# A change to a kernel

A Trainium2 kernel in raw Bass. Each change is traced through the code before it is run; then its result is given, and at the end why.

## The inputs

From the reference program:

~~~python
kernel_name = 'mk_gnn_preln_d4_gnn_r8_5c631a'
~~~

The reference program's inputs, by name, type and shape:

~~~text
x: float32 [12500, 64]
src: int32 [200000]
dst: int32 [200000]
edge_attr_64: float32 [200000, 64]
edge_weight: float32 [200000]
edge_weight_n2: float32 [200000]
L0_gnn_msg_W1: float32 [192, 64]
L0_gnn_msg_b1: float32 [64]
L0_gnn_msg_W2: float32 [64, 64]
L0_gnn_msg_b2: float32 [64]
L0_gnn_upd_W1: float32 [128, 64]
L0_gnn_upd_b1: float32 [64]
L0_gnn_upd_W2: float32 [64, 64]
L0_gnn_upd_b2: float32 [64]
L1_gnn_W: float32 [64, 64]
L1_gnn_b: float32 [64]
L1_gnn_deg_coeff: float32 [2]
L1_gnn_coeff_param: float32 [3]
L1_gnn_scale_param: float32 [1]
L2_gnn_W1_l: float32 [64, 64]
L2_gnn_b1_l: float32 [64]
L2_gnn_W1_r: float32 [64, 64]
L2_gnn_W2_l: float32 [64, 64]
L2_gnn_b2_l: float32 [64]
L2_gnn_W2_r: float32 [64, 64]
L3_gnn_attn_w: float32 [128, 1]
L3_gnn_lin_w: float32 [64, 128]
L3_gnn_lin_b: float32 [64]
~~~

## The kernel

This version passes the check below. Parts that the changes do not touch are left out, as marked.

~~~python
from contextlib import ExitStack
import concourse.bass as bass
from concourse import mybir
P = 128
D = 64
TPC = 8
CE = P * TPC
U = 8
LEAD = 4
HOTS = 4
PARTS = 4
KEPT = (2, 6)
KRING = 4
GT = 10
NEG = -1.0e30
BIG = 1.0e30
TOP = 96
SB = 256
TG = 30
# ... lines 20 to 22 left out
JP = TG // 2
# ... lines 24 to 29 left out
AX = mybir.AxisListType.X
class Step:
    def __init__(self, sem):
        self.sem, self.before = sem, 0
    def at(self, g):
        return self.before + g + 1
def gnn_kernel(nc, a, out):
    N, E = a["x"].shape[0], a["src"].shape[0]
# ... lines 38 to 42 left out
    NPAD = NT * P
# ... lines 44 to 48 left out
    NGR = -(-E // GE)
    NSB = -(-N // SB)
    TWICE_G = NGR * GE - E
    assert NGR % 2 and NSB % 2 and NSB // 2 == 24 and E >= GE
    with ExitStack() as ctx:
# ... lines 54 to 59 left out
        msg_src = dram("msg_src", (NPAD, D))
# ... lines 61 to 70 left out
        soft = dram("soft", (NPAD, D + 2))
        kept_chunks = [c for c in range(C - 1) if c % U in KEPT]
        kept_rows = dram("kept_rows", (len(kept_chunks), P, TPC * D))
        soft_dst = dram("soft_dst", (NPAD, 1))
        X = sb("X", [P, NT, D])
        acc = sb("acc", [P, NPAD])
# ... lines 77 to 81 left out
        ident = sb("ident", [P, P])
# ... lines 83 to 85 left out
        small = sb("small", [P, 32])
# ... lines 87 to 117 left out
        ps = ctx.enter_context(nc.psum_tensor("ps", [P, 8, 512], F32))
# ... lines 119 to 122 left out
        def hold(eng):
            eng.sem_inc(s_held, 1)
# ... lines 125 to 219 left out
        SPAN, PB = 66, 7
        parts = [(b, PB * b, min(PB, GT - PB * b)) for b in range(-(-GT // PB))]
# ... lines 222 to 232 left out
        def products(pe, lhsT, k, w, place):
            m = w.shape[1]
            for b, t0, n in parts:
                for t in range(n):
                    lo = (t0 + t) * P
                    ins = pe.matmul(ps[:, place + b, t * SPAN:t * SPAN + m], lhsT[0:k, lo:lo + P], w, start=True, stop=True)
            return ins
        def phase(name, take, plan, rows):
            with ExitStack() as scratch:
# ... lines 242 to 250 left out
                rest = rN if take == "msg" else xc
# ... lines 252 to 297 left out
                    done(dve.tensor_tensor(tN[s][:], tN[s][:], group_of(keepN, g), ALU.add), "pre")
# ... lines 299 to 318 left out
                    done(dve.tensor_tensor(tN[s][:], tN[s][:], group_of(keepN, g), ALU.add), "pre")
# ... lines 320 to 347 left out
                    done(dve.tensor_tensor(rest[s][:], whole(s), piece(g, 0), ALU.subtract), "rest")
# ... lines 349 to 550 left out
        def edge_pass(name, stages, src_table, cols, bufs, programs, rows_user, oh_user="sums", win_user="pre",
                      last_stage="acc", win_table=None, wcols=0, edges=False, oht=F32, kept=(), paces=(), hots=HOTS, parts=False):
            with ExitStack() as scope:
# ... lines 554 to 590 left out
                with nc.Fori(0, rounds) as r:
                    def at(c, back=0):
                        return c + (1 + U - back)
# ... lines 594 to 611 left out
                    def wait_loads(eng, h, turn):
                        eng.wait_ge(loaded[h % 2], turn * (U // 2 * load_inc) + (h // 2 + 1 - U // 2) * load_inc)
                    K = dict(S=S, B=B, at=at, hots=hots, rows_user=rows_user, oh_user=oh_user, wait_gather=wait_gather, wait_loads=wait_loads, chunks=chunks)
                    def run(eng, key):
                        chunks(eng, *[(lag, lambda c, h, turn, last, f=f: f(K, eng, c, h, turn)) for lag, f in programs[key]])
                    def gather(eng, c, h, turn):
                        if h in kept:
                            return
                        eng.wait_ge(S[rows_user], at(c, U))
                        eng.wait_ge(S["idx"], at(c))
# ... lines 622 to 629 left out
                    def gather_tile(eng, h, j):
                        eng.indirect_dma_start(B["G"][h][:, j, :], None, src_table, bass.IndirectOffsetOnAxis(
                            ap=B["idx"][h][:, j:j + 1], axis=0)).then_inc(gathered[h], 16)
                    with nc.Block() as block:
                        if load_inc:
                            @block.sync
                            def _(sp):
                                def body(c, h, turn, last):
                                    b = h % 2
                                    if win_table is not None:
                                        first = sp.value_load(base_i[0:1, bass.ds(c, 1)], min_val=0, max_val=N)
                                        sp.wait_ge(S[win_user], at(c, 2))
                                        hold(sp)
                                        with nc.allow_non_contiguous_dma("a window's column"):
                                            sp.dma_start(B["win"][b][:], win_table[bass.ds(first, P), 0:wcols]).then_inc(loaded[b], 16)
                                    if edges:
                                        sp.wait_ge(S["edge_turned"], at(c, 2))
                                        hold(sp)
                                        lo = E - CE if last else c * CE
                                        rows = a["edge_attr_64"][bass.ds(lo, CE), :].rearrange("(p j) d -> p j d", j=TPC)
                                        sp.dma_start(B["edge"][b][:], rows).then_inc(loaded[b], 16)
                                def load_kept(c, h, turn, last):
                                    if h in kept:
                                        sp.wait_ge(S[rows_user], at(c, U))
                                        hold(sp)
                                        q = (turn + -1) * len(kept) + kept.index(h)
                                        sp.dma_start(B["G"][h][:].rearrange("p j d -> p (j d)"), kept_rows[bass.ds(q, 1)].rearrange("o p n -> p (o n)")).then_inc(kept_in[h], 16)
# ... lines 657 to 661 left out
                        def _(dve):
                            for s in S.values():
                                dve.sem_inc(s, U)
# ... lines 665 to 690 left out
        banks = lambda b: ps[:, b:b + 2, :].rearrange("p b q -> p (b q)").rearrange("p (j n) -> p j n", n=P)
        def one_hot(K, dve, c, h, turn):
            S, B, at, b = K["S"], K["B"], K["at"], h % 2
            dve.tensor_scalar(B["drel"][b][:], cols_of(dstf, c), base_bc[:, bass.ds(c, 1)], None, ALU.subtract).then_inc(S["drel"], 1)
            dve.wait_ge(S[K["oh_user"]], at(c, K["hots"]))
            dve.wait_ge(S["drel"], at(c))
            dve.tensor_tensor(B["OH"][h % K["hots"]][:], iota_all, wide(B["drel"][b][:], P), ALU.is_equal).then_inc(S["oh"], 1)
        def one_hot_pairs(K, dve, c, h, turn):
            S, B, at, b = K["S"], K["B"], K["at"], h % 2
            dve.tensor_scalar(B["drel"][b][:], cols_of(dstf, c), base_bc[:, bass.ds(c, 1)], None, ALU.subtract).then_inc(S["drel"], 1)
            dve.wait_ge(S["sums"], at(c, K["hots"]))
            dve.wait_ge(S["drel"], at(c))
            pairs = B["drel"][b][:].rearrange("p (a o t) -> p a o t", o=1, t=2).broadcast_to([P, TPC // 2, P, 2])
            dve.tensor_tensor(B["OH"][h % K["hots"]][:], B["iota2"][:], pairs, ALU.is_equal).then_inc(S["oh"], 1)
        def hot_of(K, h, j):
            return K["B"]["OH"][h % K["hots"]][:, j // 2, :, j % 2]
        turned_b = ps[:, 0, :].bitcast(BF16)
        def turn_pairs(K, pe, c, h, turn):
            S, B, at, b = K["S"], K["B"], K["at"], h % 2
            pe.wait_ge(S["oh"], at(c))
            pe.wait_ge(S["oht"], at(c, 1))
            hold(pe)
            for j in range(TPC):
                ins = pe.transpose(turned_b[:, j * P:(j + 1) * P], hot_of(K, h, j), ident_b[:])
            ins.then_inc(S["oh_turned"], 1)
        def sum_parts(K, pe, c, h, turn):
            S, B, at = K["S"], K["B"], K["at"]
            pe.wait_ge(S["mid"], at(c))
            pe.wait_ge(S["lo"], at(c))
            pe.wait_ge(S["acc"], at(c, 2))
            for j in range(TPC):
                for k in range(3):
                    ins = pe.matmul(ps[0:D + 1, 6 + h % 2, 0:P], B["M"][h % PARTS][:, j, k, :], hot_of(K, h, j),
                                    start=(j == 0 and k == 0), stop=(j == TPC - 1 and k == 2))
            ins.then_inc(S["sums"], 1)
        def part_act_mid(K, act, c, h, turn):
            S, B, at, b = K["S"], K["B"], K["at"], h % 2
            act.wait_ge(S["rest"], at(c))
            w = B["rest"][b].shape[2]
            act.activation(B["M"][h % PARTS][:, :, 1, 0:w], B["rest"][b][:], ACT.Copy).then_inc(S["mid"], 1)
        def part_dve_lo(K, dve, c, h, turn):
            S, B, at, b = K["S"], K["B"], K["at"], h % 2
            dve.wait_ge(S["mid"], at(c))
            w = B["rest"][b].shape[2]
            dve.tensor_tensor(B["M"][h % PARTS][:, :, 2, 0:w], B["rest"][b][:], B["M"][h % PARTS][:, :, 1, 0:w], ALU.subtract).then_inc(S["lo"], 1)
        def copy_indices(K, act, c, h, turn):
            S, B, at = K["S"], K["B"], K["at"]
            act.wait_ge(S[K["rows_user"]], at(c, U))
            hold(act)
            act.activation(B["idx"][h][:], cols_of(srci, c), ACT.Copy).then_inc(S["idx"], 1)
        def turn_one_hot(K, pe, c, h, turn):
            S, B, at, b = K["S"], K["B"], K["at"], h % 2
            pe.wait_ge(S["oh"], at(c))
            pe.wait_ge(S["oht"], at(c, 1))
            for j in range(TPC):
                ins = pe.transpose(banks(0)[:, j, :], B["OH"][h % K["hots"]][:, j, :], ident[:])
            ins.then_inc(S["oh_turned"], 1)
        def take_one_hot(K, act, c, h, turn, user):
            S, B, at, b = K["S"], K["B"], K["at"], h % 2
            act.wait_ge(S["oh_turned"], at(c))
            act.wait_ge(S[user], at(c, 2))
            act.activation(B["OHT"][b][:], banks(0), ACT.Copy).then_inc(S["oht"], 1)
        def sum_by_node(K, pe, rows, m, c, h):
            S, B, at = K["S"], K["B"], K["at"]
            pe.wait_ge(S["acc"], at(c, 2))
            for j in range(TPC):
                ins = pe.matmul(ps[0:m, 6 + h % 2, 0:P], rows(j), B["OH"][h % K["hots"]][:, j, :], start=(j == 0), stop=(j == TPC - 1))
            ins.then_inc(S["sums"], 1)
        def add_sums(K, dve, m, c, h):
            S, at = K["S"], K["at"]
            first = dve.value_load(base_i[0:1, bass.ds(c, 1)], min_val=0, max_val=N)
            dve.wait_ge(S["sums"], at(c))
            dve.wait_ge(S["acc"], at(c, 1))
            w = acc[0:m, bass.ds(first, P)]
            dve.tensor_tensor(w, w, ps[0:m, 6 + h % 2, 0:P], ALU.add).then_inc(S["acc"], 1)
        def msg_dve_split(K, dve, c, h, turn):
            S, B, at, b = K["S"], K["B"], K["at"], h % 2
            hi, mid, lo = (B["winp"][b][:, k * D:(k + 1) * D] for k in range(3))
            K["wait_loads"](dve, h, turn)
            dve.wait_ge(S["pre"], at(c, 2))
            dve.tensor_copy(hi, B["win"][b][:]).then_inc(S["wp_hi"], 1)
            dve.wait_ge(S["wp_hi"], at(c))
            dve.tensor_tensor(B["wrest"][b][:], B["win"][b][:], hi, ALU.subtract).then_inc(S["wp_rest"], 1)
            dve.wait_ge(S["wp_rest"], at(c))
            dve.tensor_copy(mid, B["wrest"][b][:]).then_inc(S["wp_mid"], 1)
            dve.wait_ge(S["wp_mid"], at(c))
            dve.tensor_tensor(lo, B["wrest"][b][:], mid, ALU.subtract).then_inc(S["wp_lo"], 1)
# ... lines 778 to 810 stand in the diff
            for q in range(TPC // 2):
                ins = pe.transpose(banks(2)[:, q, :], B["edge"][b][:, 2 * q:2 * q + 2, :].rearrange("p j d -> p (j d)"), ident[:])
            ins.then_inc(S["edge_turned"], 1)
        def msg_pe(K, pe, c, h, turn):
            S, B, at, b = K["S"], K["B"], K["at"], h % 2
            pe.wait_ge(S["edgeT"], at(c))
            pe.wait_ge(S["oht"], at(c))
            pe.wait_ge(S["wp_lo"], at(c))
            pe.wait_ge(S["summed"], at(c, 2))
            for q in range(TPC // 2):
                pe.matmul(ps[:, 4 + b, 2 * q * D:(2 * q + 2) * D], B["edgeT"][b][:, q, :], w_edge[:], start=True, stop=False)
                for j in (2 * q, 2 * q + 1):
                    for k in range(3):
# ... lines 824 to 829 stand in the diff
            with ExitStack() as scope:
                def buf(n, shape, dt=F32):
                    return scope.enter_context(nc.sbuf_tensor("g_" + n, shape, dt))
                src_i, dst_i = buf("src_i", [P, NGR, TG], I32), buf("dst_i", [P, NGR, TG], I32)
                src, dst, blk, part, ew, ew2, soft_p = (buf(n, [P, NGR, TG]) for n in ("src", "dst", "blk", "part", "ew", "ew2", "softplus"))
                recs = buf("recs", [P, NGR, KF, TG], BF16)
                lo_hi, ends, lim = buf("lo_hi", [P, 2, NGR]), buf("ends", [NGR, 2]), buf("lim", [P, NT // 2])
                hi = buf("hi", [P, NGR])
                in_, made, cut, turned, saved, plus, weighed = (scope.enter_context(nc.semaphore("g_" + n))
                                                          for n in ("in", "made", "cut", "turned", "saved", "plus", "weighed"))
                with nc.Block() as block:
# ... lines 841 to 857 left out
                    def _(dve):
                        dve.wait_ge(in_, 128)
                        dve.tensor_scalar(ew2[:], ew2[:], coef[:, 0:1], coef[:, 1:2], ALU.mult, ALU.add)
                        dve.drain()
                        dve.scalar_tensor_tensor(soft_p[:], ew2[:], -1.0, ew2[:], ALU.mult, ALU.min).then_inc(plus, 1)
# ... lines 863 to 865 left out
                        dve.tensor_scalar(part[:], src[:], 1.0 / SB, 0.5 / SB - 0.5, ALU.mult, ALU.add).then_inc(made, 1)
                        dve.wait_ge(made, 3)
                        dve.tensor_scalar(blk[:], part[:], ROUND, ROUND, ALU.add, ALU.subtract).then_inc(made, 1)
                        dve.wait_ge(cut, 2)
                        dve.scalar_tensor_tensor(part[:], blk[:], -float(SB), src[:], ALU.mult, ALU.add)
# ... lines 871 to 874 left out
                        dve.tensor_reduce(lo_hi[:, 0, :], dst[:], AX, ALU.min)
                        dve.tensor_reduce(lo_hi[:, 1, :], dst[:], AX, ALU.max).then_inc(made, 1)
# ... lines 877 to 880 left out
                        dve.tensor_tensor(ew[:], ew[:], ew2[:], ALU.mult)
                        dve.drain()
                        dve.tensor_tensor(ew[:], ew[:], part[:], ALU.mult).then_inc(weighed, 1)
# ... lines 884 to 886 left out
                        dve.tensor_tensor(ew[:], ew[:], recs[:, :, 2, :], ALU.subtract)
# ... lines 888 to 890 left out
                        dve.tensor_tensor(recs[:, :, 4, :], ew[:], recs[:, :, 3, :], ALU.subtract).then_inc(weighed, 1)
                        dve.wait_ge(turned, 1)
                        dve.tensor_reduce(ends[:, 0:1], ps[0:NGR, 0, 0:P], AX, ALU.min)
                        dve.tensor_reduce(ends[:, 1:2], ps[0:NGR, 1, 0:P], AX, ALU.max).then_inc(made, 1)
# ... lines 895 to 897 left out
                        dve.tensor_copy(hi[:], ps[:, 3, 0:NGR])
                        dve.tensor_scalar(lim[:], iota_f[:, 0:NT // 2], float(SB), None, ALU.mult)
# ... lines 900 to 910 left out
                    def _(act):
# ... lines 912 to 914 left out
                        act.activation(soft_p[:], soft_p[:], ACT.Ln, bias=small[:, 1:2]).then_inc(plus, 1)
# ... lines 916 to 934 left out
        def gather_kept(pool):
# ... lines 936 to 951 left out
            pool.memset(acc[:, 0:KRING * TPC * D], 0.0).then_inc(s_acc0, 1)
            pool.inc_swdge_sem(gathered[0:KRING], [n * (16 * TPC) for n in count], mode="sub")
        def build_slots(name, groups, depth, final):
            with ExitStack() as scope:
# ... lines 956 to 959 left out
                left = [scope.enter_context(nc.semaphore(f"{name}_left{k}")) for k in range(depth)]
# ... lines 961 to 964 left out
                oh, carry, totS = buf("oh", [P, JP, NSB, 2], BF16), buf("carry", [TG, JP, NSB, 2], BF16), buf("totS", [TG, NSB, 2], BF16)
# ... lines 966 to 968 left out
                cols, ids, rows = buf("cols", [P, 2, NSB]), buf("ids", [P, 2 * NSB], BF16), buf("rows", [2 * NSB, P], BF16)
# ... lines 970 to 973 left out
                def at(g, back=0):
                    return g + (1 + depth - back)
# ... lines 976 to 993 left out
                def sp_body(sp, g, b, turn):
                    sp.wait_ge(S["fields"], at(g, depth))
                    hold(sp)
                    sp.dma_start(recb[b][:].rearrange("p k j -> p (k j)"), rec_b[bass.ds(g, 1)].rearrange("o p n -> p (o n)")).then_inc(loaded[b], 16)
                    sp.dma_start(recf[b][:], rec_f[bass.ds(g, 1)].rearrange("o p n -> p (o n)")).then_inc(loaded[b], 16)
                def sp_store(sp, g, b, turn):
                    sp.wait_ge(S["rows"], at(g))
                    sp.wait_ge(S["base"], at(g))
                    hold(sp)
                    sp.dma_start(srow[bass.ds(g, 1)].rearrange("o (s n) -> (o s) n", n=P), rows[b][0:NSB, :]).then_inc(left[b], 16)
                    sp.dma_start(pair_rows[:, 0, bass.ds(g * P, P)], rows[b][0:NSB, :]).then_inc(left[b], 16)
                    sp.dma_start(pair_rows[:, 1, bass.ds(g * P, P)], rows[b][NSB:2 * NSB, :]).then_inc(left[b], 16)
                    sp.dma_start(dcol[bass.ds(g, 1)].rearrange("o p n -> p (o n)"), cols[b][:, 0, :]).then_inc(left[b], 16)
                    sp.dma_start(bcol[:, bass.ds(g * NSB, NSB)], cols[b][:, 1, :]).then_inc(left[b], 16)
                def dve_body(dve, g, b, turn):
                    dve.wait_ge(S["cnt"], at(g, depth))
                    dve.wait_ge(loaded[b], (turn + 1) * 32)
                    dve.tensor_tensor(oh[b][:], iota_s[:], over_s(recb[b][:, 0, :], NSB), ALU.is_equal).then_inc(S["oh"], 1)
                    dve.tensor_scalar(dlo[b][:], recf[b][:], gbase[:, bass.ds(g, 1)], -1.0, ALU.subtract, ALU.subtract).then_inc(S["dlo"], 1)
                    dve.tensor_scalar(t[b][:, 0, :], recf[b][:], gbase[:, bass.ds(g, 1)], SB / 2 - 0.5, ALU.subtract, ALU.subtract).then_inc(S["off"], 1)
                    dve.wait_ge(S["routed"], at(g, depth))
                    dve.wait_ge(S["oh"], at(g))
# ... lines 1016 to 1019 left out
                    dve.tensor_tensor(carry[b][:], over_j(totS[b][:]), over_s(before_j[:], NSB), ALU.mult).then_inc(S["carry"], 1)
# ... lines 1021 to 1024 left out
                    dve.tensor_tensor(t[b][:, 1, :], t[b][:, 0, :], t[b][:, 0, :], ALU.mult).then_inc(S["inside"], 1)
                    dve.wait_ge(S["cnt"], at(g))
                    dve.tensor_tensor(flat(prod[b][:]).rearrange("p (k n) -> p k n", n=NB), ps[:, 1:4, 0:NB], flat(oh[b][:]).rearrange("p (k n) -> p k n", n=NB),
                                      ALU.mult).then_inc(S["prod"], 1)
                    dve.tensor_tensor(cmax[:], cmax[:], ps[:, 7, 256:256 + NSB], ALU.max).then_inc(S["most"], 1)
                    dve.wait_ge(S["prod"], at(g))
                    dve.tensor_reduce(t[b][:, 2, :].rearrange("p (a t) -> p a t", t=2), prod[b][:].rearrange("p a s t -> p a t s"), AX, ALU.add).then_inc(S["rank"], 1)
                    dve.wait_ge(S["rank"], at(g))
                    dve.tensor_scalar(t[b][:, 3, :], t[b][:, 2, :], gstate[:, 2:3], -1.0, ALU.subtract, ALU.subtract).then_inc(S["late"], 1)
# ... lines 1034 to 1187 left out
        STEPS, BATCH, RING = NSB // 2 + 1, 5, 5
# ... lines 1189 to 1192 left out
        def att_slots():
            with ExitStack() as scope:
# ... lines 1195 to 1205 left out
                with nc.Fori(0, rounds) as r:
                    with ExitStack() as inner:
# ... lines 1208 to 1211 left out
                        RW = 2 * PC * P
                        rows = [left[:, k * (RW // 2):(k + 1) * (RW // 2)].bitcast(BF16).rearrange("p (f n) -> p f n", f=2) for k in range(2)]
# ... lines 1214 to 1221 left out
                        def sp_load(sp, i, s):
# ... lines 1223 to 1226 left out
                            if isinstance(i, int) and i == 0 and s < QS:
                                for g in range(q * PC, q * PC + m):
                                    first = sp.value_load(gbase_i[0:1, g:g + 1], min_val=0, max_val=N)
# ... lines 1230 to 1278 left out
                            dve.tensor_tensor(v, v, Vp[s % 4][:, 0:m, 0:D], ALU.subtract).then_inc(S["rest"], 1)
# ... lines 1280 to 1282 left out
                            dve.tensor_tensor(Vp[s % 4][:, 0:m, 2 * D:3 * D], V[s % 4][:, 0:m, :], Vp[s % 4][:, 0:m, D:2 * D], ALU.subtract).then_inc(S["lo"], 1)
# ... lines 1284 to 1293 left out
                        def dve_weight(dve, i, s):
# ... lines 1295 to 1309 left out
                            dve.scalar_tensor_tensor(t[:, 5, 0:m], t[:, 3, 0:m], 0.0, mine[:, 1, :], ALU.min, ALU.mult).then_inc(S["neg"], 1)
# ... lines 1311 to 1314 left out
                        def dve_add(dve, i, s):
# ... lines 1316 to 1318 left out
                            dve.wait_ge(S["summed"], n + 1)
                            dve.tensor_reduce(red[:], ps[:, 4 + s // QS, 0:6 * D].rearrange("p (h k d) -> p h d k", h=2, d=D), AX, ALU.add).then_inc(S["red"], 1)
# ... lines 1321 to 1355 left out
                        def pe_sum(pe, i, s):
                            b, q, n, m = place(i, s)
                            pe.wait_ge(S["lo"], n + 1)
# ... lines 1359 to 1366 left out
                            ins.then_inc(S["summed"], 1)
# ... lines 1368 to 1392 left out
        def slot_sums(name):
            with ExitStack() as scope:
                S = {n: scope.enter_context(nc.semaphore(f"{name}_{n}")) for n in "ohT ohd gathered taken summed red turned added".split()}
# ... lines 1396 to 1404 left out
                with nc.Fori(0, rounds) as r:
                    with ExitStack() as inner:
                        def buf(n, shape, dt=F32, k=2):
                            return [inner.enter_context(nc.sbuf_tensor(f"{name}_{n}{i}", shape, dt)) for i in range(k)]
                        rows, ohT = buf("rows", [P, 2 * BATCH * P], BF16, RING), buf("ohT", [P, 2, 2 * BATCH * P], BF16)
                        cols, ohd = buf("cols", [P, NSB]), buf("ohd", [P, 2, SB], BF16, RING)
                        G, red = buf("G", [P, 2, 3 * D], BF16, RING), buf("red", [P, 2, D])
# ... lines 1412 to 1414 left out
                        def sp_load(sp, i, s):
                            g, q, n, m = place(i, s)
                            if q == 0:
                                need(sp, S["ohd"], n - STEPS)
                                hold(sp)
                                sp.dma_start(cols[s // STEPS][:], dcol[bass.ds(g, 1)].rearrange("o p n -> p (o n)")).then_inc(cols_in[s // STEPS], 16)
                            if q % BATCH == 0:
# ... lines 1422 to 1424 left out
                                sp.dma_start(rows[ring][:, 0:w], srow[bass.ds(g, 1), 2 * q * P:2 * q * P + w].broadcast_to([P, w])).then_inc(rows_in[ring], 16)
# ... lines 1426 to 1440 left out
                        def dve_reduce(dve, i, s):
# ... lines 1442 to 1445 left out
                            dve.wait_ge(S["summed"], n + 1)
                            view = ps[:, 5 + s // STEPS, 0:6 * D].rearrange("p (h k d) -> p h d k", h=2, d=D)
                            dve.tensor_reduce(red[s // STEPS][:], view, AX, ALU.add).then_inc(S["red"], 1)
                        def dve_add(dve, i, s):
# ... lines 1450 to 1452 left out
                            first = dve.value_load(gbase_i[0:1, bass.ds(g, 1)], min_val=0, max_val=N)
                            dve.wait_ge(S["turned"], g + 1)
                            need(dve, S["added"], g)
                            w = acc[0:D, bass.ds(first, SB)]
                            dve.tensor_tensor(w, w, ps[0:D, 7, 0:SB], ALU.add).then_inc(S["added"], 1)
                        def act_take(act, i, s):
                            g, q, n, m = place(i, s)
                            act.wait_ge(S["gathered"], n + 1)
                            need(act, S["summed"], n - RING + 1)
                            act.activation(G[s % RING][:, 0:m, :], ps[:, s % RING, 0:m * 3 * D].rearrange("p (c n) -> p c n", c=m), ACT.Copy).then_inc(S["taken"], 1)
# ... lines 1463 to 1474 left out
                        def pe_sum(pe, i, s):
# ... lines 1476 to 1480 left out
                            for c in range(m):
                                for half in range(2):
                                    ins = pe.matmul(ps[:, 5 + s // STEPS, half * 3 * D:(half + 1) * 3 * D], ohd[s % RING][:, c, half * P:(half + 1) * P], G[s % RING][:, c, :],
                                                    start=(q == 0 and c == 0 and half == 0), stop=(q == STEPS - 1 and c == m - 1), skip_group_check=True)
                            ins.then_inc(S["summed"], 1)
                        def pe_turn(pe, i, s):
# ... lines 1487 to 1491 left out
                            hold(pe)
                            for half in range(2):
                                ins = pe.transpose(ps[0:D, 7, half * P:(half + 1) * P], red[s // STEPS][:, half, :], ident[:])
                            ins.then_inc(S["turned"], 1)
                        with nc.Block() as block:
                            @block.sync
                            def _(sp):
                                with nc.allow_non_contiguous_dma("rows for every partition"):
# ... lines 1500 to 1506 left out
                            def _(act):
                                flow(act, (0, act_take))
                            @block.tensor
                            def _(pe):
                                flow(pe, (0, pe_gather), (2, pe_sum), (16, pe_turn))
                        with nc.Block() as block:
                            @block.sync
                            def _(sp):
                                for s in [*S.values(), *rows_in, *cols_in, s_held]:
                                    sp.sem_clear(s)
                    build_slots(name + "_next", rebuild, 1, False)
        def soft_act_prep(K, act, c, h, turn):
# ... lines 1519 to 1527 stand in the diff
            act.activation(B["Q"][b][:, 0:TOP], B["q"][b][:, 7:8].broadcast_to([P, TOP]), ACT.Exp).then_inc(S["ratio"], 1)
        def soft_act_ex(K, act, c, h, turn):
            S, B, at, b = K["S"], K["B"], K["at"], h % 2
            act.wait_ge(S["e4"], at(c))
# ... lines 1532 to 1542 stand in the diff
            K["wait_gather"](pe, h, turn)
            pe.wait_ge(S["top"], at(c, 1))
            for j in range(TPC):
                pe.transpose(banks(2)[:, j, :], B["G"][h][:, j, D + 1:D + 2].broadcast_to([P, P]), ident[:])
            pe.wait_ge(S["mrow"], at(c))
            pe.wait_ge(S["top_row"], at(c, 1))
            pe.matmul(ps[:, 5, 2 * P:2 * P + 1], B["mrow"][b][:], small[0:1, 1:2], start=True, stop=True).then_inc(S["old"], 1)
# ... lines 1550 to 1560 stand in the diff
            dve.wait_ge(S["top_row"], at(c, 1))
            dve.wait_ge(S["old"], at(c, 2))
            hold(dve)
            dve.tensor_copy(B["mrow"][b][:], acc[TOP:TOP + 1, bass.ds(first, P)]).then_inc(S["mrow"], 1)
        def soft_dve_top(K, dve, c, h, turn):
            S, B, at, b = K["S"], K["B"], K["at"], h % 2
            q, em, t_dst = B["q"][b], B["em"][b], B["win"][b]
            dve.wait_ge(S["old"], at(c))
            dve.wait_ge(S["oht"], at(c))
            hold(dve)
            dve.tensor_tensor_reduce(B["junk"][0][:], two_banks(2), B["pen"][b].rearrange("p j n -> p (j n)"), 1.0, NEG, ALU.add, ALU.max,
                                     q[:, 2:3]).then_inc(S["top"], 1)
            dve.tensor_copy(q[:, 0:1], ps[:, 5, 2 * P:2 * P + 1])
            dve.wait_ge(S["top"], at(c))
            dve.tensor_tensor(q[:, 1:2], ps[:, 5, 2 * P:2 * P + 1], q[:, 2:3], ALU.max).then_inc(S["new"], 1)
            K["wait_loads"](dve, h, turn)
            dve.wait_ge(S["new"], at(c))
            dve.wait_ge(S["rows"], at(c, 2))
            dve.tensor_copy(B["Q"][b][:, TOP:TOP + 1], q[:, 1:2])
            dve.tensor_scalar(q[:, 3:5], q[:, 0:2], t_dst[:, 0:1], None, ALU.add).then_inc(S["u"], 1)
# ... lines 1581 to 1596 stand in the diff
            dve.wait_ge(S["e2"], at(c))
            dve.tensor_tensor(e[:, 2], e[:, 1], sp2[:, 1], ALU.subtract).then_inc(S["e3"], 1)
            dve.wait_ge(S["e3"], at(c))
            dve.tensor_scalar(e[:, 3], e[:, 2], 0.0, None, ALU.min).then_inc(S["e4"], 1)
# ... lines 1601 to 1615 stand in the diff
        def soft_dve_row(K, dve, c, h, turn):
            S, B, at, b = K["S"], K["B"], K["at"], h % 2
# ... lines 1618 to 1624 stand in the diff
                              "p": [(1, "own"), (1, "src"), (0, "turned"), (1, "dst")]},
              [(msg_src, "rowsrc", D, "src_row", 1), (msg_dst, "tN", D, "dst_row", 1)])
        work = acc[:, 4 * C * TPC:]
        lo_hi = work[:, 0:2 * C].rearrange("p (k c) -> p k c", k=2)
        hi_bc = work[:, 2 * C:3 * C]
        lim = work[:, 3 * C:3 * C + NT]
        s_kept = sem("dst_kept")
        c_v, c_a, c_p = sem("setup_dve"), sem("setup_act"), sem("setup_pe")
        setup_end = 4 * C * TPC + 3 * C + NT
        with nc.Block() as block:
            @block.gpsimd
            def _(pool):
                pool.memset(acc[:, setup_end:NPAD], 0.0).then_inc(s_acc0, 1)
# ... lines 1638 to 1643 left out
            def _(dve):
# ... lines 1645 to 1647 left out
                dve.tensor_reduce(lo_hi[:, 0, :], dstf[:], AX, ALU.min).then_inc(c_v, 1)
                dve.tensor_reduce(lo_hi[:, 1, :], dstf[:], AX, ALU.max).then_inc(c_v, 1)
                dve.tensor_copy(coef[:, 6:7], coef[:, 5:6]).then_inc(c_v, 1)
                dve.wait_ge(c_v, 4)
                dve.scalar_tensor_tensor(coef[:, 7:8], coef[:, 6:7], -1.0, coef[:, 6:7], ALU.mult, ALU.min).then_inc(c_v, 1)
                dve.tensor_reduce(coef[:, 8:9], coef[:, 2:5], AX, ALU.max).then_inc(c_v, 1)
                dve.wait_ge(c_v, 6)
                dve.tensor_scalar(coef[:, 2:5], coef[:, 2:5], coef[:, 8:9], None, ALU.subtract).then_inc(c_v, 1)
                dve.wait_ge(c_a, 3)
                dve.scalar_tensor_tensor(coef[:, 6:7], coef[:, 6:7], 0.0, coef[:, 7:8], ALU.max, ALU.add).then_inc(c_v, 1)
                dve.tensor_reduce(coef[:, 8:9], coef[:, 10:13], AX, ALU.add).then_inc(c_v, 1)
# ... lines 1659 to 1661 left out
                dve.tensor_scalar(coef[:, 10:13], coef[:, 10:13], coef[:, 9:10], coef[:, 6:7], ALU.mult, ALU.mult).then_inc(c_v, 1)
# ... lines 1663 to 1665 left out
                for k in range(4):
                    dve.tensor_reduce(small[0:HALF, 2 + k:3 + k], ps[0:HALF, k, 0:P], AX,
# ... lines 1668 to 1677 left out
                dve.tensor_tensor(hi_bc, hi_bc, base_bc[:], ALU.subtract).then_inc(c_v, 1)
# ... lines 1679 to 1681 left out
                dve.tensor_reduce(small[:, 6:7], hi_bc, AX, ALU.max).then_inc(c_v, 1)
                dve.tensor_scalar(lim, iota_f[:, 0:NT], float(P), None, ALU.mult).then_inc(c_v, 1)
                dve.wait_ge(c_v, 28)
                dve.tensor_scalar(lim, lim, small[:, 6:7], None, ALU.is_le).then_inc(c_v, 1)
                dve.wait_ge(c_v, 29)
                dve.tensor_reduce(small[:, 7:8], lim, AX, ALU.add).then_inc(c_v, 1)
                dve.wait_ge(c_v, 30)
                dve.tensor_copy(rounds_i[:], small[0:1, 7:8]).then_inc(c_v, 1)
                dve.wait_ge(c_v, 31)
            @block.scalar
            def _(act):
# ... lines 1693 to 1696 left out
                act.activation(coef[:, 7:8], coef[:, 7:8], ACT.Ln, bias=small[:, 1:2]).then_inc(c_a, 1)
            @block.tensor
            def _(pe):
                pe.wait_ge(c_v, 3)
                for k in range(4):
                    pe.transpose(ps[0:HALF, k, 0:P], lo_hi[:, k // 2, (k % 2) * HALF:(k % 2 + 1) * HALF], ident[:])
                pe.transpose(ps[0:D, 4, 0:D + 1], w_msg2[:], ident[0:D + 1, 0:D + 1])
                pe.transpose(ps[0:D, 5, 0:D], w_lin[:, 0:D], ident[0:D, 0:D])
                pe.transpose(ps[0:D, 6, 0:D], w_lin[:, D:2 * D], ident[0:D, 0:D]).then_inc(c_p, 1)
                pe.wait_ge(c_v, 19)
                for k in range(4):
                    pe.matmul(ps[:, k, 0:HALF], bc(small[0:HALF, 2 + k:3 + k], [HALF, P]), ident[0:HALF, 0:HALF],
                              start=True, stop=True)
                pe.matmul(ps[0:D + 1, 7, 0:D], w_msg2T[:], w_upd1[:], start=True, stop=True).then_inc(c_p, 1)
# ... lines 1711 to 1725 stand in the diff
        phase("after_msg", "msg", {"v": [(4, "rest"), (2, "xc"), (1, "z"), (2, "var"), (2, "h"), (3, "wh"), (1, "x_msg"), (3, "norm2"), (4, "lo")],
                                   "a": [(2, "square"), (2, "std"), (0, "sums"), (2, "hT"), (1, "zT"), (4, "mid"), (3, "wh_square"), (3, "norm"), (3, "hi")],
                                   "p": [(1, "mean"), (2, "turned"), (1, "z_turned"), (3, "own"), (1, "upd")]},
              [(att, "T", 3 * (D + 1), "pieces", 4)])
        att_slots()
        phase("after_att", "prop", {"v": [(1, "xc"), (1, "var"), (2, "rest"), (2, "own"), (1, "h"), (2, "lo")],
                                    "a": [(1, "square"), (1, "std"), (2, "mid"), (1, "hi"), (1, "hT")],
                                    "p": [(2, "own"), (1, "turned")]},
              [])
        slot_sums("sage1")
        phase("after_sage1", "sage1", {"v": [(1, "mean"), (2, "rest"), (2, "own"), (2, "lo")], "a": [(0, "sums"), (1, "hi"), (2, "mid"), (1, "hT")],
# ... lines 1737 to 1743 left out
        with nc.Block() as block:
            @block.sync
            def _(sp):
                sp.dma_start(dstf[:].rearrange("p c j -> p (c j)"), dst_kept[:]).then_inc(again, 16)
                sp.dma_start(srci[:, 0:C - 1, :], by_edge(a["src"], 0, C - 1)).then_inc(again, 16)
                sp.dma_start(srci[:, C - 1:C, :], by_edge(a["src"], E - CE, 1)).then_inc(again, 16)
                sp.wait_ge(again, 48)
        phase("after_sage2", "sage2", {"v": [(1, "mean"), (2, "xc"), (2, "var"), (3, "scores"), (2, "h")],
# ... lines 1752 to 1766 stand in the diff
        with nc.Block() as block:
            @block.sync
            def _(sp):
                sp.dma_start(out[0:FULL * P].rearrange("(t p) d -> p t d", p=P), X[:, 0:FULL, :]).then_inc(s_out, 16)
                sp.dma_start(out[FULL * P:N], X[0:TAIL, FULL, :]).then_inc(s_out, 16)
                sp.wait_ge(s_out, 32)
def kernel(**inputs):
    import numpy as _np
# ... lines 1775 to 1787 left out
~~~

## The check

Each version is built for the chip and then run in the instruction-level simulator with its race detector on. The run must end, and the outputs must be finite and agree with the reference within bounds. A version can fail by a data race, a semaphore race, a deadlock, NaN or inf, wrong values, a read of memory that it has not written, or a refusal by the build. The simulator fills memory that was never written with NaN and refuses most reads of bytes that still belong to an earlier tile. The race detector takes semaphore waits and drains, with what follows from them, as order. Queue order serves between TensorE's matmuls and transposes, except in the row-tile case below; on another engine it does not order a compute instruction's write after an earlier compute instruction's read, whatever the distance. It also counts as data races, when nothing orders them, two engines on one PSUM bank and 32-partition quadrant, reads included; two matmuls from different row tiles of one tiling mode into one bank and quadrant; and two Pool instructions in which different Q7 cores both read or both write the same 16 partitions, the cores being counted from each operand's start partition. A wait on an engine's compute instruction covers its earlier compute instructions. Most reads of SBUF or PSUM bytes last written under another tensor's name are refused, padding included.

## Change 1, to the kernel above

~~~diff
--- before.py
+++ after.py
@@ -778,33 +778,23 @@
         def msg_dve(K, dve, c, h, turn):
             S, B, at, b = K["S"], K["B"], K["at"], h % 2
             dve.wait_ge(S["pre"], at(c))
-            dve.wait_ge(S["rest"], at(c, 2))
+            dve.wait_ge(S["sums"], at(c, 2))
             K["wait_gather"](dve, h, turn)
-            dve.tensor_tensor(B["msg"][b][:], ps[:, 4 + b, :].rearrange("p (j d) -> p j d", d=D), B["G"][h][:], ALU.add).then_inc(S["summed"], 1)
+            dve.tensor_tensor(B["msg"][b][:, :, 0:D], ps[:, 4 + b, :].rearrange("p (j d) -> p j d", d=D), B["G"][h][:], ALU.add).then_inc(S["summed"], 1)
         def msg_dve_add(K, dve, c, h, turn):
             add_sums(K, dve, D + 1, c, h)
         def msg_act_prep(K, act, c, h, turn):
-            S, B, at, b = K["S"], K["B"], K["at"], h % 2
-            act.wait_ge(S["oh_turned"], at(c))
-            act.wait_ge(S["pre"], at(c, 2))
-            hold(act)
-            act.activation(B["OHT"][b][:], turned_b.rearrange("p (j n) -> p j n", n=P), ACT.Copy).then_inc(S["oht"], 1)
+            take_one_hot(K, act, c, h, turn, "pre")
+            S, B, at, b = K["S"], K["B"], K["at"], h % 2
             act.wait_ge(S["edge_turned"], at(c))
             act.activation(B["edgeT"][b][:], banks(2)[:, 0:TPC // 2, :], ACT.Copy).then_inc(S["edgeT"], 1)
-        def msg_act_hi(K, act, c, h, turn):
+        def msg_act(K, act, c, h, turn):
             S, B, at, b = K["S"], K["B"], K["at"], h % 2
             act.wait_ge(S["summed"], at(c))
-            act.wait_ge(S["sums"], at(c, PARTS))
-            hold(act)
-            act.activation(B["M"][h % PARTS][:, :, 0, 0:D], B["msg"][b][:], ACT.Relu).then_inc(S["hi"], 1)
-        def msg_dve_rest(K, dve, c, h, turn):
-            S, B, at, b = K["S"], K["B"], K["at"], h % 2
-            dve.wait_ge(S["hi"], at(c))
-            dve.wait_ge(S["lo"], at(c, 2))
-            dve.scalar_tensor_tensor(B["rest"][b][:], B["msg"][b][:], 0.0, B["M"][h % PARTS][:, :, 0, 0:D], ALU.max, ALU.subtract).then_inc(S["rest"], 1)
+            act.activation(B["msg"][b][:, :, 0:D], B["msg"][b][:, :, 0:D], ACT.Relu).then_inc(S["msg"], 1)
         def msg_pe_prep(K, pe, c, h, turn):
             S, B, at, b = K["S"], K["B"], K["at"], h % 2
-            turn_pairs(K, pe, c, h, turn)
+            turn_one_hot(K, pe, c, h, turn)
             K["wait_loads"](pe, h, turn)
             pe.wait_ge(S["edgeT"], at(c, 1))
             hold(pe)
@@ -824,6 +814,10 @@
                         ins = pe.matmul(ps[:, 4 + b, j * D:(j + 1) * D], B["OHT"][b][:, j, :], B["winp"][b][:, k * D:(k + 1) * D],
                                         start=False, stop=(k == 2 and j % 2 == 1))
             ins.then_inc(S["pre"], 1)
+        def msg_pe_sum(K, pe, c, h, turn):
+            S, B, at, b = K["S"], K["B"], K["at"], h % 2
+            pe.wait_ge(S["msg"], at(c))
+            sum_by_node(K, pe, lambda j: B["msg"][b][:, j, :], D + 1, c, h)
         def by_group(v, lo, n):
             return v[lo:lo + n * GE].rearrange("(g p j) -> p g j", p=P, j=TG)
         def group_setup():
@@ -1519,9 +1513,11 @@
             S, B, at, b = K["S"], K["B"], K["at"], h % 2
             act.wait_ge(S["oh_turned"], at(c))
             act.wait_ge(S["top"], at(c, 2))
-            act.activation(B["pen"][b][:], banks(0), ACT.Identity, bias=small[:, 8:9], scale=BIG)
+            hold(act)
+            act.activation(B["pen"][b][:], turned_b.rearrange("p (j n) -> p j n", n=P), ACT.Identity, bias=small[:, 8:9], scale=BIG)
             act.wait_ge(S["spread"], at(c, 2))
-            act.activation(B["OHT"][b][:], banks(0), ACT.Copy).then_inc(S["oht"], 1)
+            hold(act)
+            act.activation(B["OHT"][b][:], turned_b.rearrange("p (j n) -> p j n", n=P), ACT.Copy).then_inc(S["oht"], 1)
         def soft_act_ratio(K, act, c, h, turn):
             S, B, at, b = K["S"], K["B"], K["at"], h % 2
             act.wait_ge(S["em"], at(c))
@@ -1532,11 +1528,11 @@
             act.activation(B["e"][b][:, 4], B["e"][b][:, 3], ACT.Exp).then_inc(S["ex"], 1)
         def soft_pe_spread(K, pe, c, h, turn):
             S, B, at, b = K["S"], K["B"], K["at"], h % 2
-            pe.wait_ge(S["em"], at(c))
             pe.wait_ge(S["oht"], at(c))
-            pe.wait_ge(S["e3"], at(c, 1))
+            pe.wait_ge(S["both"], at(c, 1))
+            pe.wait_ge(S["em_lo"], at(c))
             for j in range(TPC):
-                ins = pe.matmul(ps[:, 4, 2 * j:2 * j + 2], B["OHT"][b][:, j, :], B["em"][b][:], start=True, stop=True)
+                ins = pe.matmul(ps[:, 4, 6 * j:6 * j + 6], B["OHT"][b][:, j, :], B["emp"][b][:].rearrange("p k t -> p (k t)"), start=True, stop=True)
             ins.then_inc(S["spread"], 1)
         def soft_pe_scores(K, pe, c, h, turn):
             S, B, at, b = K["S"], K["B"], K["at"], h % 2
@@ -1550,11 +1546,9 @@
         def soft_pe_rows(K, pe, c, h, turn):
             S, B, at, b = K["S"], K["B"], K["at"], h % 2
             pe.wait_ge(S["ratio"], at(c))
-            pe.wait_ge(S["scaled"], at(c, 2))
-            pe.matmul(ps[0:TOP + 1, 5, b * P:(b + 1) * P], B["Q"][b][:], ident[:], start=True, stop=True).then_inc(S["rows"], 1)
-        def soft_pe_sum(K, pe, c, h, turn):
-            pe.wait_ge(K["S"]["msg"], K["at"](c))
-            sum_by_node(K, pe, lambda j: K["B"]["msg"][h % 2][:, j, :], D + 1, c, h)
+            pe.wait_ge(S["scaled"], at(c, 4))
+            pe.wait_ge(S["top_row"], at(c, 4))
+            pe.matmul(ps[0:TOP + 1, 1, h % 4 * P:(h % 4 + 1) * P], B["Q"][b][:], ident[:], start=True, stop=True).then_inc(S["rows"], 1)
         def soft_dve_old(K, dve, c, h, turn):
             S, B, at, b = K["S"], K["B"], K["at"], h % 2
             first = dve.value_load(base_i[0:1, bass.ds(c, 1)], min_val=0, max_val=N)
@@ -1581,16 +1575,31 @@
             dve.wait_ge(S["u"], at(c))
             dve.scalar_tensor_tensor(q[:, 5:7], q[:, 3:5], 0.01, q[:, 3:5], ALU.mult, ALU.max).then_inc(S["l"], 1)
             dve.wait_ge(S["l"], at(c))
-            dve.wait_ge(S["spread"], at(c, 2))
+            dve.wait_ge(S["em_lo"], at(c, 2))
             dve.tensor_tensor(q[:, 7:8], q[:, 5:6], q[:, 6:7], ALU.subtract)
             dve.tensor_copy(em[:, 0:1], t_dst[:, 0:1])
             dve.tensor_copy(em[:, 1:2], q[:, 6:7]).then_inc(S["em"], 1)
+        def soft_dve_split(K, dve, c, h, turn):
+            S, B, at, b = K["S"], K["B"], K["at"], h % 2
+            em, emr, emp = B["em"][b], B["emr"][b], B["emp"][b]
+            dve.wait_ge(S["em"], at(c))
+            dve.wait_ge(S["spread"], at(c, 2))
+            dve.tensor_copy(emp[:, 0], em[:]).then_inc(S["em_hi"], 1)
+            dve.wait_ge(S["em_hi"], at(c))
+            dve.tensor_tensor(emr[:], em[:], emp[:, 0], ALU.subtract).then_inc(S["em_rest"], 1)
+            dve.wait_ge(S["em_rest"], at(c))
+            dve.tensor_copy(emp[:, 1], emr[:]).then_inc(S["em_mid"], 1)
+            dve.wait_ge(S["em_mid"], at(c))
+            dve.tensor_tensor(emp[:, 2], emr[:], emp[:, 1], ALU.subtract).then_inc(S["em_lo"], 1)
         def soft_dve_score(K, dve, c, h, turn):
             S, B, at, b = K["S"], K["B"], K["at"], h % 2
             e, G = B["e"][b], B["G"][h]
-            sp2 = ps[:, 4, 0:2 * TPC].rearrange("p (j k) -> p k j", k=2)
+            sp2 = B["both"][b][:].rearrange("p j t -> p t j")
             K["wait_gather"](dve, h, turn)
             dve.wait_ge(S["spread"], at(c))
+            dve.wait_ge(S["e3"], at(c, 2))
+            dve.tensor_reduce(B["both"][b][:], ps[:, 4, 0:6 * TPC].rearrange("p (j k t) -> p j t k", k=3, t=2), AX, ALU.add).then_inc(S["both"], 1)
+            dve.wait_ge(S["both"], at(c))
             dve.tensor_tensor(e[:, 0], G[:, :, D + 1], sp2[:, 0], ALU.add).then_inc(S["e1"], 1)
             dve.wait_ge(S["e1"], at(c))
             dve.scalar_tensor_tensor(e[:, 1], e[:, 0], 0.01, e[:, 0], ALU.mult, ALU.max).then_inc(S["e2"], 1)
@@ -1601,15 +1610,25 @@
         def soft_dve_msg(K, dve, c, h, turn):
             S, B, at, b = K["S"], K["B"], K["at"], h % 2
             dve.wait_ge(S["ex"], at(c))
-            dve.wait_ge(S["sums"], at(c, 2))
+            dve.wait_ge(S["rest"], at(c, 2))
             dve.tensor_tensor(B["msg"][b][:], B["G"][h][:, :, 0:D + 1], wide(B["e"][b][:, 4], D + 1), ALU.mult).then_inc(S["msg"], 1)
+        def soft_act_hi(K, act, c, h, turn):
+            S, B, at, b = K["S"], K["B"], K["at"], h % 2
+            act.wait_ge(S["msg"], at(c))
+            act.wait_ge(S["sums"], at(c, PARTS))
+            act.activation(B["M"][h % PARTS][:, :, 0, :], B["msg"][b][:], ACT.Copy).then_inc(S["hi"], 1)
+        def soft_dve_rest(K, dve, c, h, turn):
+            S, B, at, b = K["S"], K["B"], K["at"], h % 2
+            dve.wait_ge(S["hi"], at(c))
+            dve.wait_ge(S["lo"], at(c, 2))
+            dve.tensor_tensor(B["rest"][b][:], B["msg"][b][:], B["M"][h % PARTS][:, :, 0, :], ALU.subtract).then_inc(S["rest"], 1)
         def soft_dve_add(K, dve, c, h, turn):
             S, B, at, b = K["S"], K["B"], K["at"], h % 2
             first = dve.value_load(base_i[0:1, bass.ds(c, 1)], min_val=0, max_val=N)
             w = acc[0:D + 1, bass.ds(first, P)]
             dve.wait_ge(S["rows"], at(c))
             dve.wait_ge(S["acc"], at(c, 1))
-            dve.tensor_tensor(w, w, ps[0:D + 1, 5, b * P:(b + 1) * P], ALU.mult).then_inc(S["scaled"], 1)
+            dve.tensor_tensor(w, w, ps[0:D + 1, 1, h % 4 * P:(h % 4 + 1) * P], ALU.mult).then_inc(S["scaled"], 1)
             dve.wait_ge(S["sums"], at(c))
             dve.wait_ge(S["scaled"], at(c))
             dve.tensor_tensor(w, w, ps[0:D + 1, 6 + b, 0:P], ALU.add).then_inc(S["acc"], 1)
@@ -1618,7 +1637,7 @@
             first = dve.value_load(base_i[0:1, bass.ds(c, 1)], min_val=0, max_val=N)
             dve.wait_ge(S["rows"], at(c))
             hold(dve)
-            dve.tensor_copy(acc[TOP:TOP + 1, bass.ds(first, P)], ps[TOP:TOP + 1, 5, b * P:(b + 1) * P]).then_inc(S["top_row"], 1)
+            dve.tensor_copy(acc[TOP:TOP + 1, bass.ds(first, P)], ps[TOP:TOP + 1, 1, h % 4 * P:(h % 4 + 1) * P]).then_inc(S["top_row"], 1)
         two_banks = lambda b: ps[:, b:b + 2, :].rearrange("p b q -> p (b q)")
         phase("enter", None, {"v": [(0, "xc"), (0, "var"), (1, "own"), (0, "h"), (1, "dst_row")],
                               "a": [(0, "square"), (0, "std"), (1, "src_row"), (0, "hT")],
@@ -1711,15 +1730,13 @@
         zero_sums()
         group_setup()
         build_slots("slots", NGR, 2, True)
-        edge_pass("msg", "drel oh idx oh_turned oht edge_turned edgeT wp_hi wp_rest wp_mid wp_lo pre summed hi rest mid lo sums acc", msg_src, D,
-                  [("edgeT", [2 * D, TPC // 2, P], F32, 2), ("msg", [P, TPC, D], F32, 2), ("rest", [P, TPC, D], F32, 2),
+        edge_pass("msg", "drel oh idx oh_turned oht edge_turned edgeT wp_hi wp_rest wp_mid wp_lo pre summed msg sums acc", msg_src, D,
+                  [("edgeT", [2 * D, TPC // 2, P], F32, 2), ("msg", [P, TPC, D + 1], F32, 2),
                    ("winp", [P, 3 * D], BF16, 2), ("wrest", [P, D], F32, 2)],
-                  {"dve": [(LEAD + 3, msg_dve_rest), (LEAD, one_hot_pairs), (LEAD + 3, part_dve_lo), (LEAD + 1, msg_dve_split), (LEAD + 2, msg_dve), (LEAD + 4, msg_dve_add)],
-                   "act": [(0, copy_indices), (LEAD + 3, part_act_mid), (LEAD + 1, msg_act_prep), (LEAD + 2, msg_act_hi)],
-                   "pe": [(LEAD + 1, msg_pe_prep), (LEAD + 2, msg_pe), (LEAD + 4, sum_parts)]},
+                  {"dve": [(LEAD, one_hot), (LEAD + 1, msg_dve_split), (LEAD + 2, msg_dve), (LEAD + 3, msg_dve_add)], "act": [(0, copy_indices), (LEAD + 1, msg_act_prep), (LEAD + 2, msg_act)],
+                   "pe": [(LEAD + 1, msg_pe_prep), (LEAD + 2, msg_pe), (LEAD + 3, msg_pe_sum)]},
                   rows_user="summed", win_user="wp_rest", win_table=msg_dst, wcols=D, edges=True, oht=BF16, kept=KEPT,
-                  paces=(("sums", U + 1), ("oh_turned", U - 3), ("pre", U - 2)),
-                  hots=2 * HOTS, parts=True)
+                  paces=(("sums", U), ("oh_turned", U - 3), ("pre", U - 2)))
         edge_cols.close()
         tables = ExitStack()
         T = tables.enter_context(nc.sbuf_tensor("T", [P, NT, 3 * (D + 1)], BF16))
@@ -1752,15 +1769,16 @@
                                        "a": [(0, "sums"), (2, "square"), (2, "std"), (2, "hT")],
                                        "p": [(1, "mean"), (3, "own"), (2, "turned")]},
               [(soft, "hN", D + 2, "row", 3), (soft_dst, "tS", 1, "row", 3)])
-        edge_pass("soft", "drel oh idx oh_turned oht mrow old top new u l em ratio spread rows e1 e2 e3 e4 ex msg scaled top_row sums acc",
+        edge_pass("soft", "drel oh idx oh_turned oht mrow old top new u l em em_hi em_rest em_mid em_lo ratio spread both rows e1 e2 e3 e4 ex msg hi rest mid lo scaled top_row sums acc",
                   soft, D + 2,
-                  [("msg", [P, TPC, D + 1], F32, 2), ("q", [P, 8], F32, 2), ("e", [P, 5, TPC], F32, 2), ("em", [P, 2], F32, 2),
+                  [("msg", [P, TPC, D + 1], F32, 2), ("rest", [P, TPC, D + 1], F32, 2), ("emr", [P, 2], F32, 2), ("emp", [P, 3, 2], BF16, 2), ("both", [P, TPC, 2], F32, 2), ("q", [P, 8], F32, 2), ("e", [P, 5, TPC], F32, 2), ("em", [P, 2], F32, 2),
                    ("mrow", [1, P], F32, 2), ("Q", [P, TOP + 1], F32, 2), ("pen", [P, TPC, P], F32, 2), ("junk", [P, CE], F32, 1)],
-                  {"dve": [(LEAD + 1, soft_dve_old), (LEAD, one_hot), (LEAD + 2, soft_dve_score), (LEAD + 1, soft_dve_top), (LEAD + 2, soft_dve_msg),
-                           (LEAD + 3, soft_dve_add), (LEAD + 1, soft_dve_row)],
-                   "act": [(0, copy_indices), (LEAD + 2, soft_act_ex), (LEAD, soft_act_prep), (LEAD + 1, soft_act_ratio)],
-                   "pe": [(LEAD + 2, soft_pe_spread), (LEAD + 1, soft_pe_scores), (LEAD, turn_one_hot), (LEAD + 3, soft_pe_sum), (LEAD + 1, soft_pe_rows)]},
-                  rows_user="msg", win_user="em", win_table=soft_dst, wcols=1, paces=(("spread", U - 2), ("oh_turned", U - 4), ("sums", U - 1)))
+                  {"dve": [(LEAD + 1, soft_dve_old), (LEAD + 3, soft_dve_rest), (LEAD, one_hot_pairs), (LEAD + 2, soft_dve_score), (LEAD + 3, part_dve_lo), (LEAD + 1, soft_dve_top), (LEAD + 2, soft_dve_msg),
+                           (LEAD + 4, soft_dve_add), (LEAD + 1, soft_dve_row), (LEAD + 1, soft_dve_split)],
+                   "act": [(0, copy_indices), (LEAD + 3, part_act_mid), (LEAD + 2, soft_act_ex), (LEAD, soft_act_prep), (LEAD + 1, soft_act_ratio), (LEAD + 2, soft_act_hi)],
+                   "pe": [(LEAD + 2, soft_pe_spread), (LEAD + 1, soft_pe_scores), (LEAD, turn_pairs), (LEAD + 4, sum_parts), (LEAD + 1, soft_pe_rows)]},
+                  rows_user="msg", win_user="em", win_table=soft_dst, wcols=1, oht=BF16,
+                  paces=(("spread", U - 2), ("oh_turned", U - 4), ("sums", U)), hots=2 * HOTS, parts=True)
         edge_cols.close()
         phase("leave", "soft", {"v": [(1, "soft")], "a": [(0, "sums")], "p": [(1, "mean")]}, [])
         s_out = sem("out")
~~~

### Trace

1. The hunks in order.
- `msg_dve` waits `sums` at(c,2) and writes `msg[..., 0:D]`. `msg_act_prep` uses `take_one_hot` on `banks(0)`. `msg_act` does Relu in place. `msg_dve_rest` goes. `msg_pe_prep` uses `turn_one_hot`.
- New `msg_pe_sum` sums D+1 columns of `msg` into banks 6/7.
- `soft_act_prep` reads `turned_b` (bank 0, bf16).
- `soft_pe_spread` multiplies `OHT` by `emp` into bank 4, columns 6j to 6j+6.
- `soft_pe_rows` writes bank 1, columns h%4*128, waiting `scaled` and `top_row` at(c,4).
- `soft_dve_top` waits `em_lo`. New `soft_dve_split`. `soft_dve_score` reduces bank 4 into `both`.
- New `soft_act_hi` and `soft_dve_rest`. `soft_dve_add` reads bank 1.
- `soft_dve_row` reads partition 96 of bank 1.
- The msg pass drops `parts`, `hots` and four stages, and `msg` widens to D+1.
- The soft pass gains `parts=True`, hots 8, new stages, and moves the sums to lag 8.

2. Counters. Each stage starts at U=8 (`dve.sem_inc(s, U)`) and `at(c, back)` is c+9-back, so a wait with back k means that chunk c-k has passed the stage. LEAD=4. In one step n a function of lag L handles chunk n-L, in list order.

3. Who writes column D of `msg` in the msg pass? The buffer is now `[P, TPC, D + 1]`. `msg_dve` and `msg_act` write `[:, :, 0:D]` only. `msg_pe_sum` reads `B["msg"][b][:, j, :]`, all 65 columns. In the version before, `sum_parts` read 65 columns of `M` while `msg_act_hi` wrote `0:D` and `part_act_mid` wrote `0:w` with w=64, so a fill of column 64 exists in `edge_pass`, lines 554 to 590 or 665 to 690, which are left out. Whether it also fills `msg` when `parts` is False is not printed, so this question stays open.

4. Msg pass, PSUM and buffers. `turn_one_hot` writes banks 0 and 1 for chunk c after `oht` at(c,1); `take_one_hot` reads them after `oh_turned` at(c). `OHT[b]` is rewritten after `pre` at(c,2). `edgeT[b]` is rewritten later on the same ScalarE queue, behind that `pre` wait. `msg[b]` is rewritten after `sums` at(c,2); that sum waited `msg`, which follows the Relu. With hots 4, `OH[h%4]` waits `sums` at(c,4). At step n `one_hot` takes chunk n-4 and needs the sum of chunk n-8, issued at step n-1 with lag 7. `msg_dve` on chunk n-6 needs the sum of n-8 as well. No cycle forms. The removed waits on `rest`, `lo`, `hi` leave with their buffers.

5. Soft pass, bank 1 in numbers. TensorE writes `ps[0:TOP + 1, 1, h % 4 * P:...]`: partitions 0 to 96, all four quadrants, 4 x 128 = 512 columns, which fits the bank. `turn_pairs` uses bank 0 alone (1024 bf16 = 2 KiB), so bank 1 is free of the transposes. VectorE reads bank 1 twice per chunk: `soft_dve_row` at lag 5 (partition 96, quadrant 3) and `soft_dve_add` at lag 8 (partitions 0 to 64, quadrants 0 to 2). The Trainium skill, page "PSUM — Partial Sum Buffer", states that two engines on one bank and quadrant collide even at disjoint columns. The four column slots therefore give no separation, and every read needs an order against every write to the bank.

6. What orders the write for chunk c? Its waits are `ratio` at(c), `scaled` at(c,4), `top_row` at(c,4). `ratio`(c) follows `em`(c), the last instruction of `soft_dve_top` at step n=c+5. So every VectorE instruction before that point precedes the write. The VectorE list runs old, rest, one_hot_pairs, score, part_lo, top, msg, add, row, split. `soft_dve_row` for chunk c-1 ran at step n-1 and is covered through `em`(c). `soft_dve_row` for chunk c waits `rows` at(c). Quadrant 3 closes on those two lines.

7. Is `soft_dve_add` covered? In step n it comes after `soft_dve_top` and handles chunk n-8 = c-3. Its read `dve.tensor_tensor(w, w, ps[0:D + 1, 1, ...], ALU.mult)` is not covered by `em`(c), and `scaled` at(c,4) reaches chunk c-4 only. So the write for c is not ordered after it.

8. Is the read ordered after the write instead? Its waits are `rows` at(c-3) and `acc` at(c-4). `acc` is VectorE's own stage. `soft_dve_msg` before it, on chunk c-1, waits `ex`(c-1) and `rest`. The ScalarE list runs copy, mid, ex, prep, ratio, hi, so `ex`(c-1) precedes `ratio`(c) in step n and says nothing of the write. The wait on `sums` at(c-3) comes after the multiply, and `sum_parts` stands before `soft_pe_rows` in the TensorE list. Nothing printed orders the pair.

9. First occurrence. At step 8, c=3: TensorE writes columns 384 to 512 after `ratio` at 12, `scaled` at 8, `top_row` at 8, the last two met by the start value. VectorE reads columns 0 to 128 for chunk 0 after `rows` at 9, met since step 5. A middle step, c=10, writes slot h%4=2 against the read of chunk 7, slot 3. The pair recurs until the last chunk is written. Both sides are released by `em`(c): VectorE goes on to msg and add while ScalarE does ratio and TensorE writes.

10. Why did the version before hold? There add had lag 7 and handled chunk c-2 in step n, and `soft_pe_rows` waited `scaled` at(c,2), which put the bank 5 write behind that same step's read. The matching distance at lag 8 is 3; the new wait of 4 is one short. The `paces` and `hold` touch lines left out; `hold` as printed only does `sem_inc(s_held, 1)`.

11. Bank 4. `soft_pe_spread`(c) waits `both` at(c,1), the reduce that is now the only reader; the reduce waits `spread` at(c). Columns reach 48. Both operands are bf16. `emp[b]` is written under its name before `em_lo` at(c), and rewritten after `spread` at(c,2). `both[b]` is rewritten after `e3` at(c,2). `em[b]` waits `em_lo` at(c,2).

12. Bank 0 and bank 5. Bank 0 is read on ScalarE for `pen` and `OHT` after `oh_turned`, and `oht` covers both reads for the next `turn_pairs`. Bank 5 keeps only the `old` column, guarded by `top_row` at(c,1), which covers the earlier reads in `soft_dve_top`.

13. Parts ring. `M[h%4]` waits `sums` at(c,4): hi at lag 6 needs chunk n-10, summed at step n-2. At step n rest(n-7), mid(n-7), lo(n-7) chain forward, and `sum_parts`(n-8) needs step n-1 only. With w=65 all three parts are fully written. `mrow`(c) follows `top_row` at(c,1), and scaling stays in chunk order through `acc`. No deadlock appears. The SBUF total cannot be formed from the printed lines.

14. Weighing. Column 64 of `msg` in step 3 would be met earlier, but it turns on unprinted lines. The bank 1 pair of steps 7 to 9 follows from printed waits and is unordered on every schedule, from step 8 of the soft pass on. The forecast is a data race: TensorE's write in `soft_pe_rows` for chunk c against VectorE's read in `soft_dve_add` for chunk c-3, in one bank and quadrants 0 to 2.

Verdict before the run: it fails with a data race (chance of passing: 7 in 100).

### Result

The version failed with a data race.

~~~text
PsumBankConflict: PSUM bank conflict (core 0): DVE READ(ps) and the earlier PE WRITE(ps) both use PSUM bank 1, partitions 0-31, and nothing orders them: the earlier instruction is PE instruction #77600 and engine DVE is only synchronized with PE instructions through #77567.
Prior Instruction I-29935 :  PE Matmult wait:S[soft_top_row]>=R[PE_tmp_29854] out=[dt.float32@ps_set+896:[[4096, 97], [1, 128]]] in=[dt.float32@ident_set:[[128, 128], [1, 128]], dt.float32@soft_Q1_set:[[97, 128], [1, 97]]] start_tensor_calc=True stop_tensor_calc=True tile_size=(128, 128) tile_position=(0, 0)  update:S[soft_rows]++1
Current Instruction I-27289 : DVE TensorTensor out=[dt.float32@acc_set:R[DVE_tmp_27292][[12800, 65], [1, 128]]] in=[dt.float32@acc_set:R[DVE_tmp_27292][[12800, 65], [1, 128]], dt.float32@ps_set+512:[[4096, 65], [1, 128]]] op=AluOpType.mult  update:S[soft_scaled]++1
~~~

## Trying a fix

Trace steps 7 to 9 found it: offset 896 with `soft_Q1_set` is bank 1, slot 3, of `soft_pe_rows`; offset 512 is slot 0, read by `soft_dve_add`. DVE covers PE only through #77567, not write #77600. `scaled` must reach chunk c-3.

~~~diff
--- before.py
+++ after.py
@@ -1547,5 +1547,5 @@
             S, B, at, b = K["S"], K["B"], K["at"], h % 2
             pe.wait_ge(S["ratio"], at(c))
-            pe.wait_ge(S["scaled"], at(c, 4))
+            pe.wait_ge(S["scaled"], at(c, 3))
             pe.wait_ge(S["top_row"], at(c, 4))
             pe.matmul(ps[0:TOP + 1, 1, h % 4 * P:(h % 4 + 1) * P], B["Q"][b][:], ident[:], start=True, stop=True).then_inc(S["rows"], 1)
~~~

Each bank 1 write now follows the multiply of chunk c-3, and the next multiply follows `soft_dve_row`'s wait on `rows` for chunk c, so the pair is ordered both ways. The multiply waits only for older rows and sums, and `sum_parts` stands before `soft_pe_rows`, so no cycle is expected. No buffer grows. The remaining risk is a later fault in the new split stages or left-out pacing that this stop hid. Chance of passing: 88 in 100.

The patched version passed the check.

The run confirms that `scaled` at(c, 3) orders the pair and that no later fault was hidden; the patched version was not run on a chip. It cures the fault and gives up the overlap of the write with chunk c-3's multiply and with `soft_dve_msg` before it. "waits only for older rows and sums" is false: the multiply's own waits are on `rows` and `acc`, and `soft_dve_msg` stands before it in VectorE's list, waiting `ex` and `rest`. Listing `soft_dve_add` just before `soft_dve_top` is another place to mend, untested.

## Why change 1 failed

The rule that decides the case comes from the Trainium skill, page "PSUM — Partial Sum Buffer": two engines on one bank and quadrant need an order, even at disjoint columns. Before the change, the wait on `scaled` at(c, 2) matched a multiply two chunks behind.

A chip would be harmed when the two overlap: the page reports status 1004 and mostly wrong reads (not run).

The trace in hindsight. Steps 7 to 9 decided it, and they hold.

Step 2's rule for lags and list order rested on the left-out `chunks`; the reported pair fits it. Step 3's doubt about column 64 of `msg` rested on left-out lines; the patched version leaves the msg pass as it is and passes, so that read is no fault under the check. Step 13's unformed SBUF total is settled by the build, and its finding of no deadlock held in the run. Step 10's distance of 3 is what the patched version waits, and it passed.

To carry over. When a PSUM ring is laid out as column slots of one bank, or a reader's lag moves, check each TensorE write against every access by another engine to that bank and quadrant, whichever chunk or slot it belongs to. A wait at ring depth protects the slot's own bytes; whether it also orders the accesses to the bank's other slots depends on the reader's lag.
